# A change to a kernel

A Trainium2 kernel in raw Bass for eight cores. Each change is traced through the code before it is run; then its result is given, and at the end why.

## The inputs

The reference program's inputs, by name, type and shape, before any split over the cores:

~~~text
L0_attn_x: float32 [8, 256, 256]
L0_attn_wq: float32 [256, 2048]
L0_attn_wk: float32 [256, 2048]
L0_attn_wv: float32 [256, 2048]
L0_attn_conv_q: float32 [4, 2048]
L0_attn_conv_k: float32 [4, 2048]
L0_attn_conv_v: float32 [4, 2048]
L0_attn_wfa: float32 [256, 128]
L0_attn_wfb: float32 [128, 16]
L0_attn_wb: float32 [256, 16]
L0_attn_wga: float32 [256, 128]
L0_attn_wgb: float32 [128, 2048]
L0_attn_a_log: float32 [16]
L0_attn_dt_bias: float32 [16]
L0_attn_o_norm_w: float32 [128]
L0_attn_wo: float32 [2048, 256]
L0_attn_ln1_w: float32 [256]
L0_attn_ln2_w: float32 [256]
L0_attn_w_gate: float32 [256, 1024]
L0_attn_w_up: float32 [256, 1024]
L0_attn_w_down: float32 [1024, 256]
L0_ffn_router_w: float32 [256, 8]
L0_ffn_Wa: float32 [8, 256, 128]
L0_ffn_Wb: float32 [8, 128, 256]
~~~

## The kernel

This version passes the check below. Parts that the changes do not touch are left out, as marked.

~~~python
from contextlib import ExitStack
import concourse.bass as bass
from concourse import mybir
F32 = mybir.dt.float32
F32R = mybir.dt.float32r
U32 = mybir.dt.uint32
ALU = mybir.AluOpType
ACT = mybir.ActivationFunctionType
AX = mybir.AxisListType
LOG_EXP = "natural_log_exp_and_others"
SILU = "silu_and_others"
CORES = 8
P = 128
T, D = 256, 256
KT = D // P
TT_ = T // P
H, DH = 16, 128
TAPS = 4
NE, RANK = 8, 128
PAIRS = NE // 2
LOW, INNER = 128, 1024
NM = INNER // P
GM = 3
PER = 2
UNITS = H // PER
CH = PER * TT_
N = CH * P
WSLOTS = 4
OSLOTS = 2
SUB = 32
SUBS = P // SUB
BATCH = 2
# ... lines 33 to 40 stand in the diff
BLOCKS = BATCH * CH * SUBS
SETS = P // BLOCKS
WIDE = SUB // SETS
YSLOTS = 4
EPS = 1e-6
LN_EPS = 1e-5
FAR = -30720.0
def wait(eng, sem, value):
    if value > 0:
        eng.wait_ge(sem, value)
def spread(ap, shape, axis=2):
    return ap.unsqueeze(axis).to_broadcast(shape)
class Semaphores:
    def __init__(self, nc, ctx):
        self.nc, self.all = nc, {}
        ctx.callback(self.release)
    def __call__(self, name):
        if name not in self.all:
            self.all[name] = self.nc.alloc_semaphore(name=name)
        return self.all[name]
    def release(self):
        self.nc.clear_and_free_semaphores(list(self.all.values()))
        self.nc.all_engine_barrier()
class Tiles:
    pass
class Steps:
    def __init__(self, sem):
        self.sem, self.count = sem, 0
    def next(self):
        self.count += 1
        return self.sem, 1
    def wait(self, eng):
        eng.wait_ge(self.sem, self.count)
def three_products(nc, out, left, right, halves, first=True, last=True, right_low=None, **more):
    passes = [(a, b, k) for a, b in ((0, 0), (1, 0), (0, 1)) for k in range(halves)]
    for i, (a, b, k) in enumerate(passes):
        if right_low and (b, k) == (1, 0):
            nc.tensor.wait_ge(*right_low)
        done = nc.tensor.matmul(out, left(a, k), right(b, k), start=(first and i == 0),
                                stop=(last and i == len(passes) - 1), **more)
    return done
def by_chunk(x):
    return x.rearrange("p (c i) -> p c i", c=CH)
def half(ap, second):
    return ap.rearrange("p (b c) i -> p b c i", c=TT_)[:, :, second, :]
def by_tile(bank):
    return bank[:].rearrange("p (t d) -> p t d", t=TT_)
def allocate(nc, ctx):
    def sb(name, shape, dt=F32):
        place[name] = -(-nc.sbuf_base // 32) * 32
        return ctx.enter_context(nc.sbuf_tensor(name, shape, dt))
    def rounded(name, room, at, shape):
        return nc.alloc_sbuf_tensor_at(name, shape, F32R, offset=place[room] + 4 * at)[:]
    place = {}
    g = Tiles()
    g.f_stats = sb("f_stats", [P, TT_, 6])
    g.f_mv = sb("f_mv", [P, TT_, 2])
    g.a_stats = sb("a_stats", [P, TT_, 6])
    g.a_mv = sb("a_mv", [P, TT_, 2])
    g.lnv = sb("lnv", [P, TT_])
# ... lines 101 to 137 left out
    g.q2sum = sb("u_q2sum", [P, UNITS * CH])
# ... lines 139 to 150 left out
    g.after = sb("after", [P, P])
# ... lines 152 to 177 left out
    g.taps = sb("conv_taps", [P, 3 * TAPS, H])
# ... lines 179 to 194 left out
    g.gm = [by_chunk(room[:, i * N:(i + 1) * N]) for i in range(GM)]
# ... lines 196 to 199 left out
    g.Pt = sb("Pt", [P, UNITS, CH, P])
    g.Lt = sb("Lt", [P, UNITS, CH, P])
    g.Kd = sb("Kd", [P, UNITS, PER, DH])
# ... lines 203 to 212 left out
    g.Vn = [by_chunk(x[:]) for x in g.hc]
    g.U = [by_chunk(x[:]) for x in g.conv[0:2]]
    g.St = sb("St", [P, PER, DH])
    g.QS = sb("QS", [P, CH, DH])
    g.O = by_chunk(g.conv[2][:])
    g.OG = g.xnT[:].rearrange("p k t -> p (k t)")
    g.og_parts = [rounded("og_hi", "experts_or_gates", 0, [P, UNITS, N]), rounded("og_lo", "Pt", 0, [P, UNITS, N])]
# ... lines 220 to 229 left out
    g.up_parts = [rounded("up_hi", "Lt", 0, [P, KT, INNER]), rounded("up_lo", low, size, [P, KT, INNER])]
    g.down_parts = [rounded("down_hi", "Lt", size, [P, NM, D]), rounded("down_lo", low, 2 * size, [P, NM, D])]
# ... lines 232 to 238 left out
    g.bank = [ctx.enter_context(nc.psum_tensor(f"bank{i}", [P, N], F32)) for i in range(8)]
# ... lines 240 to 272 left out
def norm_vector(nc, dve, g, S, n, x):
    stats_vector(nc, dve, g, S, n, x, "f", g.f_stats, g.f_mv)
    dve.wait_ge(S("rstd"), n + 1)
    for t in range(TT_):
        nc.vector.tensor_scalar(g.xn[:, t, :], x[:, t, :], g.f_mv[:, t, 0:1], g.rstd[:, t:t + 1], ALU.subtract,
                                ALU.mult).then_inc(S("xn"), 1)
    nc.vector.tensor_tensor(g.q1[:], g.f_mv[:, :, 1], g.rstd[:], ALU.mult).then_inc(*g.v.next())
    g.v.wait(dve)
    nc.vector.tensor_tensor(g.q2[:], g.q1[:], g.rstd[:], ALU.mult).then_inc(*g.v.next())
    g.v.wait(dve)
    nc.vector.tensor_scalar(g.q3[:], g.q2[:], float(D), 1e-24, ALU.mult, ALU.max).then_inc(S("q3"), 1)
def router_vector(nc, dve, g, S, n):
# ... lines 285 to 300 left out
    nc.vector.tensor_tensor(g.diff2[:], g.diff[:], spread(g.rn[:, :], [P, TT_, NE]), ALU.mult
# ... lines 302 to 314 left out
    nc.vector.tensor_tensor(g.chosen[:], g.ex[:], g.hits[:], ALU.mult).then_inc(*g.v.next())
# ... lines 316 to 320 left out
    nc.vector.scalar_tensor_tensor(out=g.comb[:], in0=g.chosen[:], scalar=0.5,
                                   in1=spread(g.rtotal[:, :], [P, TT_, NE]), op0=ALU.mult, op1=ALU.mult
                                   ).then_inc(*g.v.next())
    g.v.wait(dve)
def weigh(nc, dve, g, S, n, e, x, out):
    dve.wait_ge(S("down"), n * NE + e + 1)
    for t in range(TT_):
        if e > 0:
            dve.wait_ge(S("weighed"), (n * NE + e - 1) * TT_ + t + 1)
        nc.vector.scalar_tensor_tensor(
            out=out[:, t, :], in0=down_bank(g, n, e)[:, t * D:(t + 1) * D], scalar=g.comb[:, t, e:e + 1],
            in1=(x if e == 0 else out)[:, t, :], op0=ALU.mult, op1=ALU.add).then_inc(S("weighed"), 1)
# ... lines 333 to 350 left out
def taps_vector(nc, dve, g, S):
    dve.wait_ge(S("conv_T"), 1)
    for c in range(3):
        last = nc.vector.tensor_copy(g.taps[:, c * TAPS:(c + 1) * TAPS, :],
# ... lines 355 to 402 left out
def first_tensor(nc, pe, g, S):
# ... lines 404 to 409 left out
    warm(nc, g, 2)
# ... lines 411 to 420 left out
    def down(p):
        pe.wait_ge(S(f"first_down_in{2 * p}"), 16)
        pe.wait_ge(S("hc"), p + 1)
        for i in range(2):
# ... lines 425 to 430 left out
            last.then_inc(S("down"), 1)
# ... lines 432 to 434 left out
    for p in range(PAIRS):
        if p + 2 < PAIRS:
            up(p + 2)
        down(p)
        if p == 1:
            taps_tensor(nc, pe, g, S)
def second_tensor(nc, pe, g, S):
# ... lines 442 to 447 left out
    warm(nc, g, 7)
# ... lines 449 to 459 left out
    def down(p):
# ... lines 461 to 463 left out
        for i in range(2):
# ... lines 465 to 470 left out
            last.then_inc(S("down"), 1)
# ... lines 472 to 475 left out
    for p in range(PAIRS):
        if p + 2 < PAIRS:
            up(p + 2)
        down(p)
# ... lines 480 to 491 left out
def gates_vector(nc, dve, g, S):
# ... lines 493 to 502 left out
    for t in range(TT_):
        nc.vector.tensor_scalar(g.xn[:, t, :], g.x1[:, t, :], g.a_mv[:, t, 0:1], g.both[:, t:t + 1],
                                ALU.subtract, ALU.mult).then_inc(S("hid"), 1)
    dve.wait_ge(S("rstd2"), 1)
    for t in range(TT_):
        nc.vector.tensor_scalar(g.res[:, t, :], g.x1[:, t, :], g.a_mv[:, t, 0:1], g.rstd2[:, t:t + 1],
                                ALU.subtract, ALU.mult)
# ... lines 510 to 515 left out
    nc.vector.tensor_scalar(g.zb[:], g.bank[4][:, TT_ * H:2 * TT_ * H].rearrange("p (t h) -> p t h", t=TT_), -1.0, 80.0,
                            ALU.mult, ALU.min).then_inc(S("zb"), 1)
# ... lines 518 to 522 left out
    nc.vector.scalar_tensor_tensor(out=g.decay[:].rearrange("p h t -> p t h"), in0=g.softplus[:], scalar=-1.0,
                                   in1=spread(g.ea[:, :], [P, TT_, H], 1), op0=ALU.mult, op1=ALU.mult
                                   ).then_inc(S("g"), 1)
def beta_vector(nc, dve, g, S):
# ... lines 527 to 531 left out
    nc.vector.tensor_scalar(g.neg_eg[:], g.eg[:], -1.0, None, ALU.mult)
# ... lines 533 to 557 left out
def warm(nc, g, products, bank=7):
    for _ in range(products):
        nc.tensor.matmul(g.bank[bank][:, 0:P], g.ident[:], g.ident[:], start=True, stop=True)
# ... lines 561 to 566 left out
def gates_tensor(nc, pe, g, S):
    pe.wait_ge(S("taps_T"), 1)
    warm(nc, g, 18)
# ... lines 570 to 575 left out
    warm(nc, g, 4)
    pe.wait_ge(S("hT"), 1)
    pe.wait_ge(S("small_in"), SMALL_LOADS * 16)
    for w, bank in ((g.wfa, 6), (g.wga, 5)):
# ... lines 580 to 596 left out
def decay_matrix(nc, pe, g, S, u):
# ... lines 598 to 601 left out
    wait(pe, S("Pt"), u - 1)
    bank = g.bank[6 + u % 2]
# ... lines 604 to 611 left out
def turn_inverses(nc, pe, g, S, u):
    pe.wait_ge(S(f"flat_in{u % YSLOTS}"), (u // YSLOTS + 1) * 16)
    wait(pe, S("R1"), u - 1)
    nc.tensor.transpose(turned_bank(g, u)[:, 0:P], g.flat[u % YSLOTS][:].rearrange("p s x -> p (s x)"), g.ident[:]
                        ).then_inc(S("YT"), 1)
def merge_pairs(nc, pe, g, S, a):
    pe.wait_ge(S("TT"), a + 1)
    for c in range(CH):
        for q in (0, 2):
            last = nc.tensor.matmul(g.bank[1][sub(q + 1), c * SUB:(c + 1) * SUB], g.Lt[sub(q), a, c, sub(q + 1)],
                                    g.TT[sub(q), c, sub(0)], start=True, stop=True,
                                    tile_position=(q * SUB, (q + 1) * SUB))
    last.then_inc(S("F"), 1)
def turn_values(nc, pe, g, S, a):
    wait(pe, S("Vn"), a)
    for j in range(CH):
        last = nc.tensor.transpose(g.bank[0][:, j * P:(j + 1) * P], g.vT[:, a, j * P:(j + 1) * P], g.ident[:])
    last.then_inc(S("VT"), 1)
def finish_pairs(nc, pe, g, S, a):
    Y, bM = g.Y[a % YSLOTS], g.bank[1]
    pe.wait_ge(S(f"y_in{a % YSLOTS}"), (a // YSLOTS + 1) * 16 * SUBS)
    pe.wait_ge(S("F1"), a + 1)
    for c in range(CH):
        for q in (0, 2):
            nc.tensor.matmul(bM[sub(q), c * SUB:(c + 1) * SUB], g.F1[sub(q + 1), c, :], Y[sub(q + 1), c, sub(q + 1)],
                             start=True, stop=True, tile_position=((q + 1) * SUB, q * SUB))
        last = nc.tensor.matmul(bM[sub(1), (CH + c) * SUB:(CH + c + 1) * SUB], Y[sub(1), c, sub(1)],
                                g.F1[sub(1), c, :], start=True, stop=True, tile_position=(SUB, SUB))
    last.then_inc(S("X"), 1)
def merge_halves(nc, pe, g, S, a):
    pe.wait_ge(S("merged"), a + 1)
    for c in range(CH):
        last = nc.tensor.matmul(g.bank[1][LOW_HALF, c * 2 * SUB:(c + 1) * 2 * SUB], g.Lt[UP, a, c, LOW_HALF],
                                g.TT[UP, c, :], start=True, stop=True, tile_position=(0, 2 * SUB))
    last.then_inc(S("F'"), 1)
def finish_halves(nc, pe, g, S, a):
    pe.wait_ge(S("F2"), a + 1)
    for c in range(CH):
        last = nc.tensor.matmul(g.bank[1][UP, c * 2 * SUB:(c + 1) * 2 * SUB], g.F2[LOW_HALF, c, :],
                                g.Y[a % YSLOTS][LOW_HALF, c, LOW_HALF], start=True, stop=True,
                                tile_position=(2 * SUB, 0))
    last.then_inc(S("X'"), 1)
def copy_inverses(nc, act, g, S, u):
    act.wait_ge(S("YT"), u + 1)
    wait(act, S("F'"), u)
    act.wait_ge(S("blank"), 1)
    turned = turned_bank(g, u)[:, 0:P].rearrange("p (c i) -> p c i", c=CH)
    nc.scalar.activation(g.TT[sub(1), :, sub(1)], turned[sub(1)], ACT.Copy)
    nc.scalar.activation(g.TT[:, :, sub(0)], turned, ACT.Copy).then_inc(S("TT"), 1)
def copy_pairs(nc, act, g, S, a):
    act.wait_ge(S("F"), a + 1)
    for q in (1, 3):
        last = nc.scalar.activation(g.F1[sub(q)], g.bank[1][sub(q), 0:CH * SUB].rearrange("p (c i) -> p c i", c=CH),
                                    ACT.Copy)
    last.then_inc(S("F1"), 1)
def copy_merged(nc, act, g, S, a):
    act.wait_ge(S("X"), a + 1)
    nc.scalar.activation(g.TT[sub(1), :, sub(0)],
                         g.bank[1][sub(1), CH * SUB:2 * CH * SUB].rearrange("p (c i) -> p c i", c=CH),
                         ACT.Copy, scale=-1.0)
    for q in (2, 0):
        last = nc.scalar.activation(g.Y[a % YSLOTS][sub(q), :, sub(q + 1)],
                                    g.bank[1][sub(q), 0:CH * SUB].rearrange("p (c i) -> p c i", c=CH), ACT.Copy,
                                    scale=-1.0)
        if q == 2:
            last.then_inc(S("merged"), 1)
def copy_lower_half(nc, act, g, S, a):
    act.wait_ge(S("F'"), a + 1)
    nc.scalar.activation(g.F2[LOW_HALF], g.bank[1][LOW_HALF, 0:CH * 2 * SUB].rearrange("p (c i) -> p c i", c=CH),
                         ACT.Copy).then_inc(S("F2"), 1)
def copy_halves(nc, act, g, S, a):
    act.wait_ge(S("X'"), a + 1)
    nc.scalar.activation(g.Y[a % YSLOTS][UP, :, LOW_HALF],
                         g.bank[1][UP, 0:CH * 2 * SUB].rearrange("p (c i) -> p c i", c=CH), ACT.Copy, scale=-1.0
                         ).then_inc(S("Y"), 1)
def cols(u):
    return slice(u * CH, (u + 1) * CH)
# ... lines 689 to 694 stand in the diff
        if step == 0:
            dve.wait_ge(S("tap"), 3 * u + c + 1)
        else:
            dve.wait_ge(S("taps"), taps_done(u, c, step))
        for hh in range(PER):
            at = hh * T
            out = g.conv[c][:, at + s:at + T]
            last = nc.vector.scalar_tensor_tensor(
                out=out, in0=g.bank[c][:, at:at + T - s],
                scalar=g.taps[:, c * TAPS + TAPS - 1 - s, u * PER + hh:u * PER + hh + 1], in1=out, op0=ALU.mult,
                op1=ALU.add)
        last.then_inc(S("taps"), 1)
    def norm_sums(u):
        dve.wait_ge(S("k2"), u + 1)
        nc.vector.tensor_scalar(g.ssq[:, cols(u)], g.k2[:, cols(u)], EPS, None, ALU.add).then_inc(S("ssq"), 1)
    def norm_inverse(u):
        dve.wait_ge(S("ssq"), u + 1)
        nc.vector.reciprocal(g.rk[:, cols(u)], g.ssq[:, cols(u)]).then_inc(*g.v.next())
    def norm_beta(u):
        g.v.wait(dve)
        nc.vector.tensor_tensor(g.cs[:, cols(u)], g.rk[:, cols(u)],
                                g.beta[:].rearrange("p h t -> p (h t)")[:, cols(u)], ALU.mult).then_inc(*g.v.next())
    def lower(u):
        dve.wait_ge(S("KK"), u + 1)
        g.v.wait(dve)
        dve.wait_ge(S("Pt"), u + 1)
        for j in range(CH):
            last = nc.vector.scalar_tensor_tensor(
# ... lines 723 to 733 stand in the diff
        if u == 2:
            beta_vector(nc, dve, g, S)
    for r in range(1, UNITS + 1):
        front, u = r < UNITS, r - 1
        if front:
            tap(r, 0, 0)
        norm_sums(u)
        if front:
            tap(r, 0, 1)
        norm_inverse(u)
        if front:
            tap(r, 0, 2)
        norm_beta(u)
        if front:
            tap(r, 1, 0)
        lower(u)
# ... lines 750 to 757 stand in the diff
                dve.wait_ge(S("taps"), taps_done(r, 2))
                nc.vector.tensor_tensor(g.conv[2][:], g.conv[2][:], g.second[:], ALU.add).then_inc(S("v_sum"), 1)
def front_scalar(nc, act, g, S):
    def tap(u, c):
        act.wait_ge(S("qkv"), 3 * u + c + 1)
        wait(act, S("qkv_silu"), 3 * (u - 1) + c + 1)
        for s, room in ((0, g.conv[c]), (1, g.second))[:TAPS - VECTOR_TAPS[c]]:
            if s:
                act.wait_ge(S("second_blank"), 1)
                wait(act, S("v_sum"), u)
            for hh in range(PER):
                at = hh * T
                last = nc.scalar.activation(room[:, at + s:at + T], g.bank[c][:, at:at + T - s], ACT.Copy,
                                            scale=g.taps[:, c * TAPS + TAPS - 1 - s, u * PER + hh:u * PER + hh + 1])
        last.then_inc(S("tap"), 1)
    def silu(u, c):
        if c < 2:
            act.wait_ge(S("taps"), taps_done(u, c))
        else:
            act.wait_ge(S("v_sum"), u + 1)
        nc.scalar.activation((g.qT, g.kT, g.vT)[c][:, u, :], g.conv[c][:], ACT.Silu).then_inc(S("qkv_silu"), 1)
    def squares(u, bank, ready, room, sums, done):
        act.wait_ge(S(ready), u + 1)
        for j in range(CH):
            last = nc.scalar.activation(room[:, j, :], bank[:, j * P:(j + 1) * P], ACT.Square,
                                        accum_out=sums[:, u * CH + j:u * CH + j + 1])
        last.then_inc(S(done), 1)
    def keys(u):
        act.wait_ge(S("Pt"), u + 1)
        for i in range(PER):
            j = i * TT_
            last = nc.scalar.activation(g.Kd[:, u, i, :], g.bank[3][:, j * P:(j + 1) * P], ACT.Copy,
                                        scale=g.Pt[:, u, j, P - 1:P])
        last.then_inc(S("Kd"), 1)
    def decays(u):
        act.wait_ge(S("D"), u + 1)
        nc.scalar.activation(g.Pt[:, u], by_chunk(g.bank[6 + u % 2][:]), ACT.Exp).then_inc(S("Pt"), 1)
    def square_room(u):
        return by_chunk(g.gT[:, u, :]) if u < UNITS - 1 else by_chunk(g.conv[2][:])
    def gate(u):
        act.wait_ge(S("gate"), u + 1)
        wait(act, S("q2s"), u + (u < UNITS - 1))
        nc.scalar.activation(g.gT[:, u, :], g.bank[7][:], ACT.Silu).then_inc(S("gT"), 1)
    act.wait_ge(S("taps_T"), 1)
    tap(0, 0)
    gate_functions(nc, act, g, S)
    tap(0, 1)
    act.wait_ge(S("sums"), 1)
    nc.scalar.activation(g.eg[:], g.bank[4][:, P:P + H * TT_], ACT.Exp).then_inc(S("eg"), 1)
    tap(0, 2)
    for u in range(UNITS):
        decays(u)
    nc.scalar.preload_act_table_set(SILU)
    act.wait_ge(S("down"), NE)
    for c in range(2):
        silu(0, c)
    for r in range(1, UNITS + 1):
# ... lines 815 to 843 stand in the diff
        wait(pe, S("taps"), taps_done(u - 1, c))
        for hh in range(PER):
            for k in range(KT):
                last = nc.tensor.matmul(g.bank[c][:, hh * T:(hh + 1) * T],
                                        g.wqkv[:, u % WSLOTS, c, k, hh * DH:(hh + 1) * DH], g.hT[:, k, :],
                                        start=(k == 0), stop=(k == KT - 1))
        last.then_inc(S("qkv"), 1)
    def turn(u, bank, x, name):
        for j in range(CH):
            last = nc.tensor.transpose(bank[:, j * P:(j + 1) * P], x[:, u, j * P:(j + 1) * P], g.ident[:])
        last.then_inc(S(name), 1)
    def products(u, bank, x, name):
        for j in range(CH):
            at = slice(j * P, (j + 1) * P)
            last = nc.tensor.matmul(bank[:, at], g.kT[:, u, at], x[:, u, at], start=True, stop=True)
        last.then_inc(S(name), 1)
    def gate(u):
        wait(pe, S("gT"), u)
        for hh in range(PER):
            last = nc.tensor.matmul(g.bank[7][:, hh * T:(hh + 1) * T], g.wgb[:, u % WSLOTS, hh * DH:(hh + 1) * DH],
                                    g.gateT[:], start=True, stop=True)
        last.then_inc(S("gate"), 1)
    project(0, 0)
    gate_products(nc, pe, g, S)
    project(0, 1)
    decay_sums(nc, pe, g, S)
    project(0, 2)
    for u in range(UNITS):
        decay_matrix(nc, pe, g, S, u)
    for r in range(1, UNITS + 1):
        front, u = r < UNITS, r - 1
        if front:
            project(r, 0)
        if r == 1:
            project(r, 1)
# ... lines 879 to 893 stand in the diff
        if u == 0:
# ... lines 895 to 918 stand in the diff
    return 2 * sum(SHARE[:z + 1])
def pool_steps(z):
    return 2 * sum(SUB - 1 - x for x in SHARE[:z + 1])
def invert(eng, ops, own, outer, g, S, z, j):
    Lb, Y = g.Lb[lb_slot(z)], g.Yb[:, z]
    if j == 0:
        eng.wait_ge(S(f"lb_in{lb_slot(z)}"), (z // 3 + 1) * 16 * SETS)
    elif j == SHARE[z]:
        eng.wait_ge(S("vector_inv"), vector_steps(z))
    width = j // SETS + 1
    shape = [P, width, SUB - 1 - j]
    terms = outer[:, 0:shape[1] * shape[2]].rearrange("b (x i) -> b x i", x=width)
    wait(eng, own.sem, own.count)
    ops.tensor_tensor(terms, spread(Lb[:, j, j + 1:], shape, 1), spread(Y[:, 0:width, j], shape), ALU.mult
                      ).then_inc(*own.next())
    own.wait(eng)
    ops.tensor_tensor(Y[:, 0:width, j + 1:], Y[:, 0:width, j + 1:], terms, ALU.subtract).then_inc(*own.next())
SPLIT_UNITS = UNITS - 2
def back_vector(nc, dve, g, S):
    turns = [(z, j) for z in range(BATCHES) for j in range(SHARE[z])]
    steps = Steps(S("vector_inv"))
    def some_steps(r, part):
        if r < len(ROUND_STEPS):
            for _ in range(min(ROUND_STEPS[r][part], len(turns))):
                invert(dve, nc.vector, steps, g.outer[1], g, S, *turns.pop(0))
    def add_projected(p, hh):
        dve.wait_ge(S("proj"), p * PER + hh + 1)
        dve.wait_ge(S("fo"), p + 1)
        wait(dve, S("added"), p * PER + hh)
        for t in range(TT_):
            j = hh * TT_ + t
            last = nc.vector.scalar_tensor_tensor(
                out=g.res[:, t, :], in0=g.bank[6 + hh][:, t * D:(t + 1) * D],
                scalar=g.fo[:, p * CH + j:p * CH + j + 1], in1=g.res[:, t, :], op0=ALU.mult, op1=ALU.add)
            if t == TT_ - 1 or (p, hh) == (UNITS - 1, PER - 1):
                last.then_inc(S("added"), 1)
    for r in range(UNITS + 3):
        a, b, o, p = r, r - 1, r - 2, r - 3
        if 0 <= b < UNITS:
            dve.wait_ge(S("W0"), b + 1)
            wait(dve, S("Om"), b - 1)
            nc.vector.tensor_tensor(half(g.U[b % 2], 0), half(by_chunk(g.bank[2][:]), 0),
                                    spread(g.cs[:, cols(b)].rearrange("p (b c) -> p b c", c=TT_)[:, :, 0],
                                           [P, PER, DH]), ALU.mult).then_inc(S("U0"), 1)
        if p >= UNITS - 2:
            add_projected(p, 0)
        some_steps(r, 0)
        if a < UNITS:
            dve.wait_ge(S("VT"), a + 1)
            dve.wait_ge(S("nk"), 1)
            wait(dve, S("W1"), a - 1)
            nc.vector.tensor_tensor(g.Vn[a % 2], by_chunk(g.bank[0][:]),
                                    spread(g.nk[:, cols(a)], [P, CH, DH]), ALU.mult).then_inc(S("Vn"), 1)
        some_steps(r, 1)
        if 0 <= o < UNITS:
            dve.wait_ge(S("OT"), o + 1)
            dve.wait_ge(S("gT"), o + 1)
            if o == UNITS - 1:
                dve.wait_ge(S("proj"), o * PER)
            nc.vector.scalar_tensor_tensor(out=g.bank[5][:] if o < SPLIT_UNITS else g.OG, in0=g.bank[5][:],
                                           scalar=g.onorm[:, 0:1], in1=g.gT[:, o, :], op0=ALU.mult, op1=ALU.mult
                                           ).then_inc(S("OG"), 1)
        if 0 <= p < UNITS - 2:
            add_projected(p, 0)
        if 0 <= b < UNITS:
            dve.wait_ge(S("KS"), b + 1)
            for j in (1, 3):
                last = nc.vector.scalar_tensor_tensor(
                    out=g.Vn[b % 2][:, j, :], in0=g.bank[3][:, j * DH:(j + 1) * DH],
                    scalar=g.neg_eg[:, b * CH + j:b * CH + j + 1], in1=g.Vn[b % 2][:, j, :], op0=ALU.mult, op1=ALU.add)
            last.then_inc(S("R1"), 1)
        if 0 <= o < SPLIT_UNITS:
            dve.wait_ge(S("split_high"), 2 * o + 1)
            nc.vector.tensor_tensor(g.og_parts[1][:, o, :], g.bank[5][:], g.og_parts[0][:, o, :].bitcast(F32), ALU.subtract
                                    ).then_inc(S("split_low"), 1)
        if 0 <= b < UNITS:
            dve.wait_ge(S("W1"), b + 1)
            nc.vector.tensor_tensor(half(g.U[b % 2], 1), half(by_chunk(g.bank[2][:]), 1),
                                    spread(g.cs[:, cols(b)].rearrange("p (b c) -> p b c", c=TT_)[:, :, 1],
                                           [P, PER, DH]), ALU.mult).then_inc(S("U1"), 1)
        if 0 <= o < UNITS:
            dve.wait_ge(S("so"), o + 1)
            dve.wait_ge(S("cq"), 1)
            nc.vector.scalar_tensor_tensor(out=g.eo[:, cols(o)], in0=g.so[:, cols(o)], scalar=1.0 / DH,
# ... lines 1003 to 1009 stand in the diff
        if 0 <= o < SPLIT_UNITS:
            dve.wait_ge(S("split_high"), 2 * o + 2)
            nc.vector.tensor_tensor(g.wo_lo[:, o % OSLOTS], g.wo[:, o % OSLOTS], g.wo_hi[:, o].bitcast(F32), ALU.subtract
                                    ).then_inc(S("split_low"), 1)
        if 0 <= b < UNITS:
            dve.wait_ge(S("Om"), b + 1)
            dve.wait_ge(S("QSo"), b + 1)
            wait(dve, S("OT"), b)
            wait(dve, S("so"), b)
# ... lines 1019 to 1025 stand in the diff
    nc.scalar.activation(g.nk[:], g.lnk[:], ACT.Exp, scale=0.5).then_inc(S("nk"), 1)
def back_scalar(nc, act, g, S):
    for r in range(1, UNITS + 2):
        a, b, o = r, r - 1, r - 2
        if a < UNITS:
            copy_pairs(nc, act, g, S, a)
        if a < UNITS:
            copy_merged(nc, act, g, S, a)
        if 0 <= b < UNITS:
            act.wait_ge(S("S"), b + 1)
            nc.scalar.activation(g.St[:], half(by_chunk(g.bank[2][:]), 1), ACT.Copy).then_inc(S("St"), 1)
        if a < UNITS:
            copy_lower_half(nc, act, g, S, a)
        if 0 <= o < SPLIT_UNITS:
            act.wait_ge(S("OG"), o + 1)
            nc.scalar.activation(g.og_parts[0][:, o, :], g.bank[5][:], ACT.Copy).then_inc(S("split_high"), 1)
        if 0 <= o < UNITS:
            act.wait_ge(S("O"), o + 1)
            for j in range(CH):
                last = nc.scalar.activation(g.vT[:, o, j * P:(j + 1) * P], g.O[:, j, :], ACT.Square,
                                            accum_out=g.so[:, o * CH + j:o * CH + j + 1])
            last.then_inc(S("so"), 1)
        if 0 <= b < UNITS:
            act.wait_ge(S("QSm"), b + 1)
            wait(act, S("O"), b)
            act.wait_ge(S("QS_blank"), 1)
            for j in (1, 3):
                last = nc.scalar.activation(g.QS[:, j, :], g.bank[4][:, j * DH:(j + 1) * DH], ACT.Copy,
                                            scale=g.eg[:, b * CH + j:b * CH + j + 1])
            last.then_inc(S("QSo"), 1)
        if a < UNITS:
            copy_halves(nc, act, g, S, a)
        if 0 <= o < SPLIT_UNITS:
            act.wait_ge(S(f"wo_in{o % OSLOTS}"), (o // OSLOTS + 1) * 16)
            nc.scalar.activation(g.wo_hi[:, o], g.wo[:, o % OSLOTS], ACT.Copy).then_inc(S("split_high"), 1)
        if a + 1 < UNITS:
            copy_inverses(nc, act, g, S, a + 1)
        if 0 <= o < UNITS:
            act.wait_ge(S("eo"), o + 1)
            nc.scalar.activation(g.lno[:, cols(o)], g.eo[:, cols(o)], ACT.Ln).then_inc(*g.a.next())
            g.a.wait(act)
            nc.scalar.activation(g.fo[:, cols(o)], g.lno[:, cols(o)], ACT.Exp, scale=-0.5).then_inc(S("fo"), 1)
def back_tensor(nc, pe, g, S):
    bW, bS, bO = g.bank[2], g.bank[3], g.bank[4]
    def project(o, hh, tiles=range(TT_)):
        pe.wait_ge(S(f"wo_in{o % OSLOTS}"), (o // OSLOTS + 1) * 16)
        pe.wait_ge(S("OG"), o + 1)
        wait(pe, S("added"), (o - 1) * PER + hh + 1 if o else 0)
        if o == 0:
            pe.wait_ge(S("gT"), UNITS)
            pe.wait_ge(S("QK"), UNITS)
        if o < SPLIT_UNITS:
            pe.wait_ge(S("split_low"), 2 * o + 2)
        for t in tiles:
            j = hh * TT_ + t
            out = g.bank[6 + hh][:, t * D:(t + 1) * D]
            if o < SPLIT_UNITS:
                last = three_products(nc, out, lambda part, k: g.og_parts[part][:, o, j * P:(j + 1) * P],
                                      lambda part, k: (g.wo_hi[:, o], g.wo_lo[:, o % OSLOTS])[part][:, hh, :], 1)
            else:
# ... lines 1086 to 1089 left out
    def turn_next(a):
        turn_values(nc, pe, g, S, a)
        turn_inverses(nc, pe, g, S, a)
    pe.wait_ge(S("Kd"), UNITS)
    turn_next(1)
    for r in range(1, UNITS + 2):
# ... lines 1096 to 1101 left out
            wait(pe, S("U1"), b)
            for j in (0, 2):
                last = nc.tensor.matmul(bW[:, j * DH:(j + 1) * DH], Yb[:, j, :], Vn[:, j, :], start=True, stop=True)
            last.then_inc(S("W0"), 1)
        if merge:
            merge_pairs(nc, pe, g, S, a)
        if write:
            project(p, 0)
        elif merge:
            warm(nc, g, 3)
        if read:
            pe.wait_ge(S("O"), o + 1)
            wait(pe, S("OG"), o)
            for j in range(CH):
                last = nc.tensor.transpose(g.bank[5][:, j * P:(j + 1) * P], g.O[:, j, :], g.ident[:])
            last.then_inc(S("OT"), 1)
        if merge:
            finish_pairs(nc, pe, g, S, a)
        if carry:
            pe.wait_ge(S("U0"), b + 1)
            for i, j in enumerate((0, 2)):
                last = nc.tensor.matmul(bW[:, (j + 1) * DH:(j + 2) * DH], g.Kd[:, b, i, :], U[:, j, :], start=True,
                                        stop=True)
            last.then_inc(S("S"), 1)
        if write:
            project(p, 1, [0])
        elif merge:
            warm(nc, g, 2)
        if merge:
            merge_halves(nc, pe, g, S, a)
        if carry:
            pe.wait_ge(S("St"), b + 1)
            wait(pe, S("R1"), b)
            wait(pe, S("O"), b)
            if b == 0:
                pe.wait_ge(S("q2s"), UNITS)
            for x, bank, sem in ((g.kT, bS, "KS"), (g.qT, bO, "QSm")):
                for i, j in enumerate((1, 3)):
                    last = nc.tensor.matmul(bank[:, j * DH:(j + 1) * DH], x[:, b, j * P:(j + 1) * P], g.St[:, i, :],
                                            start=True, stop=True)
                last.then_inc(S(sem), 1)
        if merge:
            finish_halves(nc, pe, g, S, a)
        if carry:
            pe.wait_ge(S("R1"), b + 1)
            for j in (1, 3):
                last = nc.tensor.matmul(bW[:, j * DH:(j + 1) * DH], Yb[:, j, :], Vn[:, j, :], start=True, stop=True)
            last.then_inc(S("W1"), 1)
        if a + 1 < UNITS:
            turn_next(a + 1)
        if write:
            project(p, 1, [1])
        if r == UNITS + 1:
            warm(nc, g, 4, 0)
        if o >= UNITS - 2:
            project(o, 0)
        if o == UNITS - 1:
            project(o, 1)
        if not write and merge:
            warm(nc, g, 2)
# ... lines 1162 to 1169 stand in the diff
        if r == UNITS:
            project(o, 1)
def mlp_vector(nc, dve, g, S):
    dve.wait_ge(S("rms2"), 1)
    for t in range(TT_):
        last = nc.vector.tensor_scalar(g.xn[:, t, :], g.res[:, t, :], g.rms2[:, t:t + 1], None, ALU.mult)
    last.then_inc(S("h2"), 1)
    nc.vector.tensor_tensor(g.x2[:], g.x1[:], g.res[:], ALU.add).then_inc(S("x12"), 1)
    for k in range(KT):
        dve.wait_ge(S("h2T"), k + 1)
        nc.vector.scalar_tensor_tensor(out=g.h_parts[1][:, k, :], in0=g.bank[(0, 6)[k]][:, 0:T],
                                       scalar=g.ln2[:, k:k + 1], in1=g.h_parts[0][:, k, :].bitcast(F32), op0=ALU.mult, op1=ALU.subtract
                                       ).then_inc(S("h2_lo"), 1)
    for p in range(NM // 2):
        dve.wait_ge(S("silu"), p + 1)
        dve.wait_ge(S("mup"), p + 1)
        nc.vector.tensor_tensor(g.act_m[p % 2][:], g.bank[3 + p % 2][:], g.act_g[p % 2][:], ALU.mult
                                ).then_inc(S("act_m"), 1)
        dve.wait_ge(S("act_hi"), p + 1)
        wait(dve, S("mdown"), p - 1)
        nc.vector.tensor_tensor(g.act_lo[p % 2], g.act_m[p % 2][:], g.act_hi[p % 2].bitcast(F32), ALU.subtract
                                ).then_inc(S("act_lo"), 1)
    dve.wait_ge(S("mdown"), NM // 2)
    dve.wait_ge(S("x12"), 1)
    nc.vector.tensor_tensor(g.x2[:], g.x2[:], by_tile(g.bank[5]), ALU.add).then_inc(S("x2"), 1)
    dve.wait_ge(S("x2"), 1)
def mlp_scalar(nc, act, g, S):
    for t in range(TT_):
        act.wait_ge(S("added"), UNITS * PER + t)
        last = nc.scalar.activation(g.act_g[0][:, t * D:(t + 1) * D], g.res[:, t, :], ACT.Square,
                                    accum_out=g.ms[:, t:t + 1])
    last.then_inc(S("ms"), 1)
    act.wait_ge(S("ms"), 1)
    nc.scalar.activation(g.lnm[:], g.ms[:], ACT.Ln, scale=1.0 / D, bias=EPS).then_inc(*g.a.next())
    g.a.wait(act)
    nc.scalar.activation(g.rms2[:], g.lnm[:], ACT.Exp, scale=-0.5).then_inc(S("rms2"), 1)
    nc.scalar.preload_act_table_set(SILU)
    act.wait_ge(S("h2x"), 1)
    for k in range(KT):
        nc.scalar.activation(g.h_parts[0][:, k, :], g.bank[(0, 6)[k]][:, 0:T], ACT.Copy, scale=g.ln2[:, k:k + 1]
                             ).then_inc(S("h2T"), 1)
    for p in range(NM // 2 + 1):
        if p < NM // 2:
            act.wait_ge(S("mgate"), p + 1)
            wait(act, S("act_m"), p - 1)
            nc.scalar.activation(g.act_g[p % 2][:], g.bank[1 + p % 2][:], ACT.Silu).then_inc(S("silu"), 1)
        if p > 0:
            act.wait_ge(S("act_m"), p)
            wait(act, S("mdown"), p - 2)
            nc.scalar.activation(g.act_hi[(p - 1) % 2], g.act_m[(p - 1) % 2][:], ACT.Copy).then_inc(S("act_hi"), 1)
    nc.scalar.preload_act_table_set(LOG_EXP)
def mlp_tensor(nc, pe, g, S):
    warm(nc, g, 4, 0)
    pe.wait_ge(S("added"), UNITS * PER + TT_ - 1)
    warm(nc, g, 7)
    pe.wait_ge(S("h2"), 1)
    for k in range(KT):
        for t in range(TT_):
            last = nc.tensor.transpose(g.bank[(0, 6)[k]][:, t * P:(t + 1) * P], g.xn[:, t, k * P:(k + 1) * P], g.ident[:])
    last.then_inc(S("h2x"), 1)
    warm(nc, g, 3)
    pe.wait_ge(S("h2T"), KT)
    def up(p):
        for w, bank, sem, used in ((g.gate_parts, 1, "mgate", "silu"), (g.up_parts, 3, "mup", "act_m")):
# ... lines 1234 to 1261 left out
    warm(nc, g, 15)
# ... lines 1263 to 1277 left out
def program(nc, d):
    with ExitStack() as ctx:
        S = Semaphores(nc, ctx)
# ... lines 1281 to 1285 left out
        def _(sp):
# ... lines 1287 to 1321 left out
            def blocks_out(u):
                sp.wait_ge(S("Lt"), u + 1)
                for s in range(SUBS):
                    sp.dma_start(Ld[u // BATCH, s, u % BATCH].rearrange("c r x -> r c x"),
                                 g.Lt[s * SUB:(s + 1) * SUB, u, :, s * SUB:(s + 1) * SUB]
# ... lines 1327 to 1351 left out
            def load_next_front(u):
                sp.wait_ge(S("qkv"), 3 * (u - WSLOTS) + 3)
                load_front(u)
                sp.wait_ge(S("gate"), u - WSLOTS + 1)
# ... lines 1356 to 1395 left out
        def _(pool):
# ... lines 1397 to 1423 left out
            def masked_decays(u):
                wait(pool, S("D"), u - GM + 1)
                nc.gpsimd.tensor_tensor(g.gm[u % GM], spread(g.upto[:, :], [P, CH, P], 1),
                                        spread(g.decay[:].rearrange("p h t -> p (h t)")[:, cols(u)], [P, CH, P]),
                                        ALU.mult).then_inc(S("gm"), 1)
            def sum_v(u):
                pool.wait_ge(S("taps"), taps_done(u, 2))
                nc.gpsimd.tensor_tensor(g.conv[2][:], g.conv[2][:], g.second[:], ALU.add).then_inc(S("v_sum"), 1)
            pool.wait_ge(S("down"), NE)
# ... lines 1433 to 1438 left out
            turns = [(z, j) for z in range(BATCHES) for j in range(SHARE[z], SUB - 1)]
# ... lines 1440 to 1461 left out
        def _(act):
# ... lines 1463 to 1465 left out
            nc.scalar.preload_act_table_set(LOG_EXP)
# ... lines 1467 to 1473 left out
        def _(pe):
            pe.wait_ge(S("masks"), 1)
            warm(nc, g, 14)
# ... lines 1477 to 1512 left out
~~~

## The check

Each version is built for the chip and then run in the instruction-level simulator with its race detector on. The run must end, and the outputs must be finite and agree with the reference within bounds. A version can fail by a data race, a semaphore race, a deadlock, NaN or inf, wrong values, a read of memory that it has not written, or a refusal by the build. The simulator fills memory that was never written with NaN and refuses most reads of bytes that still belong to an earlier tile.

## Change 1, to the kernel above

~~~diff
--- before.py
+++ after.py
@@ -33,8 +33,8 @@
 BATCHES = UNITS // BATCH
 POOL_SUMS = 6
 INVERT_STEPS = (6, 10, 10)
-SHARE = (0, 0, 9, 11)
-ROUND_STEPS = ((2, 7, 0, 0), (0, 3, 2, 2), (0, 1, 3, 0))
+SHARE = (0, 0, 10, 11)
+ROUND_STEPS = ((6, 4, 0, 0), (0, 3, 2, 1), (0, 1, 3, 1))
 FAR_BATCH = 2
 PIECES = 8
 PIECE = KT * INNER // PIECES
@@ -689,6 +689,11 @@
 VECTOR_TAPS = (3, 3, 2)
 def taps_done(u, c, steps=None):
     return u * sum(VECTOR_TAPS) + sum(VECTOR_TAPS[:c]) + (VECTOR_TAPS[c] if steps is None else steps)
+def scores(nc, dve, g, S, u):
+    dve.wait_ge(S("KQ"), u + 1)
+    dve.wait_ge(S("Kd"), u + 1)
+    dve.wait_ge(S("Lt"), u + 1)
+    nc.vector.tensor_tensor(g.Pt[:, u], by_chunk(g.bank[6][:]), g.Pt[:, u], ALU.mult).then_inc(S("QK"), 1)
 def front_vector(nc, dve, g, S):
     def tap(u, c, step):
         s = step + TAPS - VECTOR_TAPS[c]
@@ -723,11 +728,6 @@
                 out=g.Lt[:, u, j, :], in0=g.bank[5][:, j * P:(j + 1) * P], scalar=g.cs[:, u * CH + j:u * CH + j + 1],
                 in1=g.Pt[:, u, j, :], op0=ALU.mult, op1=ALU.mult)
         last.then_inc(S("Lt"), 1)
-    def scores(u):
-        dve.wait_ge(S("KQ"), u + 1)
-        dve.wait_ge(S("Kd"), u + 1)
-        dve.wait_ge(S("Lt"), u + 1)
-        nc.vector.tensor_tensor(g.Pt[:, u], by_chunk(g.bank[6][:]), g.Pt[:, u], ALU.mult).then_inc(S("QK"), 1)
     steps = [(0, c, step) for c in range(3) for step in range(VECTOR_TAPS[c])]
     for u in range(UNITS):
         tap(*steps[u])
@@ -750,8 +750,7 @@
         if front:
             tap(r, 1, 1)
             tap(r, 1, 2)
-        scores(u)
-        if front:
+            scores(nc, dve, g, S, u)
             tap(r, 2, 0)
             tap(r, 2, 1)
             if r >= POOL_SUMS:
@@ -815,29 +814,32 @@
         front, u = r < UNITS, r - 1
         if front:
             tap(r, 0)
+        if not front:
+            copy_inverses(nc, act, g, S, 0)
         squares(u, g.bank[3], "KT", g.Lt[:, u], g.k2, "k2")
         if front:
             tap(r, 1)
-        else:
-            copy_inverses(nc, act, g, S, 0)
-        keys(u)
-        silu(u, 2)
-        if front:
+            keys(u)
+            silu(u, 2)
             silu(r, 0)
-        else:
-            copy_pairs(nc, act, g, S, 0)
-            gate(u)
-            key_lengths(nc, act, g, S)
-            copy_merged(nc, act, g, S, 0)
-        act.wait_ge(S("down"), NE)
-        squares(u, g.bank[4], "QT", square_room(u), g.q2sum, "q2s")
-        if front:
+            act.wait_ge(S("down"), NE)
+            squares(u, g.bank[4], "QT", square_room(u), g.q2sum, "q2s")
             tap(r, 2)
             silu(r, 1)
             gate(u)
+    u = UNITS - 1
+    copy_pairs(nc, act, g, S, 0)
+    silu(u, 2)
+    gate(u)
+    copy_merged(nc, act, g, S, 0)
+    nc.scalar.preload_act_table_set(LOG_EXP)
     copy_lower_half(nc, act, g, S, 0)
+    key_lengths(nc, act, g, S)
     copy_halves(nc, act, g, S, 0)
     copy_inverses(nc, act, g, S, 1)
+    keys(u)
+    act.wait_ge(S("down"), NE)
+    squares(u, g.bank[4], "QT", square_room(u), g.q2sum, "q2s")
 def front_tensor(nc, pe, g, S):
     def project(u, c):
         pe.wait_ge(S(f"unit_in{u % WSLOTS}"), (u // WSLOTS + 1) * 64)
@@ -879,15 +881,17 @@
         wait(pe, S("k2"), u)
         wait(pe, S("Kd"), u)
         if not front:
-            warm(nc, g, 7, 3)
+            warm(nc, g, 6, 3)
+            pe.wait_ge(S("taps"), taps_done(UNITS - 1, 1))
+            turn_inverses(nc, pe, g, S, 0)
         pe.wait_ge(S("qkv_silu"), 3 * u + 2)
         turn(u, g.bank[3], g.kT, "KT")
         wait(pe, S("Lt"), u)
         products(u, g.bank[5], g.kT, "KK")
         if not front:
+            merge_pairs(nc, pe, g, S, 0)
             gate(u)
-            pe.wait_ge(S("taps"), taps_done(UNITS - 1, 1))
-            turn_inverses(nc, pe, g, S, 0)
+            finish_pairs(nc, pe, g, S, 0)
         if front and r > 1:
             project(r, 1)
         wait(pe, S("q2s"), u)
@@ -895,24 +899,19 @@
             pe.wait_ge(S("eg"), 1)
         turn(u, g.bank[4], g.qT, "QT")
         if not front:
-            merge_pairs(nc, pe, g, S, 0)
+            turn_values(nc, pe, g, S, 0)
+            merge_halves(nc, pe, g, S, 0)
         wait(pe, S("QK"), u)
         if u == 0:
             pe.wait_ge(S("Pt"), UNITS)
         products(u, g.bank[6], g.qT, "KQ")
-        if not front:
-            turn_values(nc, pe, g, S, 0)
-            finish_pairs(nc, pe, g, S, 0)
         if front:
             project(r, 2)
         if front:
             gate(u)
+    finish_halves(nc, pe, g, S, 0)
     pe.wait_ge(S("taps"), taps_done(UNITS - 1, 2))
-    warm(nc, g, 8, 2)
-    merge_halves(nc, pe, g, S, 0)
-    warm(nc, g, 3, 2)
-    finish_halves(nc, pe, g, S, 0)
-    warm(nc, g, 3, 2)
+    warm(nc, g, 4, 2)
 def lb_slot(z):
     return z % 3
 def vector_steps(z):
@@ -1003,7 +1002,8 @@
                                            in1=g.cq[:, cols(o)], op0=ALU.mult, op1=ALU.add).then_inc(S("eo"), 1)
         if 0 <= p < UNITS:
             add_projected(p, 1)
-        if r == 0:
+        if r == 1:
+            scores(nc, dve, g, S, UNITS - 1)
             dve.wait_ge(S("q2s"), UNITS)
             nc.vector.tensor_scalar(g.cq[:], g.q2sum[:], EPS, float(DH) * EPS, ALU.add, ALU.mult).then_inc(S("cq"), 1)
         some_steps(r, 2)
@@ -1019,7 +1019,6 @@
             nc.vector.tensor_tensor(g.O, by_chunk(g.bank[4][:]), g.QS[:], ALU.add).then_inc(S("O"), 1)
         some_steps(r, 3)
 def key_lengths(nc, act, g, S):
-    nc.scalar.preload_act_table_set(LOG_EXP)
     act.wait_ge(S("ssq"), UNITS)
     nc.scalar.activation(g.lnk[:], g.ssq[:], ACT.Ln).then_inc(*g.a.next())
     g.a.wait(act)
@@ -1162,8 +1161,7 @@
         if carry:
             pe.wait_ge(S("U1"), b + 1)
             pe.wait_ge(S("QSo"), b + 1)
-            if b == 0:
-                pe.wait_ge(S("QK"), UNITS)
+            pe.wait_ge(S("QK"), b + 1)
             for j in range(CH):
                 last = nc.tensor.matmul(bO[:, j * DH:(j + 1) * DH], g.Pt[:, b, j, :], U[:, j, :], start=True, stop=True)
             last.then_inc(S("Om"), 1)
~~~

### Trace

1. Hunks in order.
- Constants: `SHARE[2]` 9→10; `ROUND_STEPS` re-dealt.
- `scores` becomes a module function with the same body: reads bank 6, rewrites `Pt[:, u]`, increments `QK`.
- `front_vector`: `scores` runs only under `front`, so for u = 0..6.
- `front_scalar`: last-round work moves. `copy_inverses(0)` precedes `squares` into `k2`. After the loop come `copy_pairs`, `silu(7,2)`, `gate(7)`, `copy_merged`, table preload, `copy_lower_half`, `key_lengths`, `copy_halves`, `copy_inverses(1)`, then `keys(7)` and the `q2s` squares.
- `front_tensor`: `turn_inverses(0)` moves before the `KT` turn; `merge_pairs`, `finish_pairs`, `turn_values`, `merge_halves`, `finish_halves` interleave with `KK`, gate, `QT`, `KQ`. Banks 0, 1, 3, 4, 5, 6, 7.
- `back_vector`: `scores(7)` and `cq` at r == 1 instead of `cq` at r == 0.
- `key_lengths` loses its preload; the caller does it.
- `back_tensor`: `QK` wait is now `b + 1` in every round.

2. Constants. UNITS = 16 // 2 = 8, BATCHES = 4. Vector turns are 10 + 11 = 21. `ROUND_STEPS` sums to 10 + 6 + 5 = 21, so every turn is issued. Pool starts z = 2 at j = 10 and waits `vector_inv` >= `vector_steps(2)` = 2·(0+0+10) = 20, which is what ten `invert` calls at two increments each give. Width for j = 9 is 9//4 + 1 = 3, with 22 columns, 66 terms; j = 10 was already used for z = 3. The counts agree.

3. `scores(7)` on the Vector queue at r = 1. Question: can an earlier reader or overwriter get at bank 6 or `Pt[:, 7]` first? `project` with o == 0 holds `pe.wait_ge(S("QK"), UNITS)` before writing bank 6, so the later read is protected. `Pt[:, 7]` as a matmul operand is read at b = 7 behind `QK` >= 8. For b = 0 the wait is `QK` >= 1, met by the first front call. Its own waits, `KQ` >= 8, `Kd` >= 8, `Lt` >= 8, need front TensorE and ScalarE work only. Closed, provided `Kd` reaches 8.

4. `cq` at r = 1. It is first used when o = 0, which is r = 2, behind `dve.wait_ge(S("cq"), 1)`. That order holds.

5. `front_tensor`, last round (u = 7, r = 8). `turn_inverses(0)` waits `flat_in0` >= 16 and now stands before `KT` and `KK` of unit 7, hence before `Lt` reaches 8. Batch 0 covers units 0 and 1, and `SHARE[0]` = 0 leaves its steps to Pool. Whether the SP queue places `blocks_out(7)` before the flat load lies in lines left out, so nothing is concluded there.

6. Banks 0 and 1 in that round. `pe.wait_ge(S("taps"), taps_done(UNITS - 1, 1))` covers the Vector taps on banks 0 and 1 for unit 7. The ScalarE reads of those banks finish before too, because step 0 of each Vector tap waits on `tap`. `merge_pairs(0)` waits `TT` >= 1; `turn_values(0)` is queued behind it. Those writes are ordered after their readers.

7. The pair exchange between TensorE and ScalarE, by hand. `copy_inverses(0)` gets `YT` = 1 and gives `TT` = 1. `squares` needs `KT` = 8, issued right after `turn_inverses(0)`; `k2` reaches 8. `merge_pairs(0)` gives `F` = 1, `copy_pairs` gives `F1` = 1, and `finish_pairs` follows TensorE's `gate(7)`, which needs `gT` >= 7, met in round 7. `silu(7,2)` needs `v_sum` >= 8. ScalarE `gate(7)` needs `gate` = 8 and `q2s` >= 7, both available. `finish_pairs` also needs `y_in0`, whose DMA is not printed. Then `X` = 1 lets `copy_merged` run and `merged` = 1.

8. Next: TensorE `turn` to bank 4 needs `q2s` >= 7, met. `merge_halves` needs `merged` = 1, and it writes the upper quadrants of bank 1 while `copy_merged` may still read `sub(0)`. The Trainium skill's PSUM page says that different quadrants of one bank may be accessed at once, so that overlap is allowed. `copy_lower_half` gives `F2`; `KQ` for unit 7 needs `QK` >= 7, given by `scores(6)`. `key_lengths` needs `ssq` >= 8, which Vector gives after `k2` = 8. `finish_halves` gives `X'` = 1, and `copy_halves` completes.

9. ScalarE then reaches `copy_inverses(nc, act, g, S, 1)`. Its first line is `act.wait_ge(S("YT"), u + 1)`, here `YT` >= 2. Question: who makes the second increment? `YT` is incremented by `turn_inverses`. The front calls it once, with unit 0. Unit 1 is turned by `turn_next(1)` in `back_tensor`.

10. `back_tensor` prints, unchanged by the diff, `pe.wait_ge(S("Kd"), UNITS)` and, immediately after, `turn_next(1)`. So TensorE issues the transpose of unit 1 only when `Kd` >= 8. `Kd` is incremented once per `keys(u)`. The front loop calls `keys(u)` only under `if front`, r = 1..7, u = 0..6: seven increments. The eighth is `keys(u)` with u = 7, which now stands directly after `copy_inverses(nc, act, g, S, 1)` on the ScalarE queue.

11. The cycle: ScalarE waits `YT` >= 2 (value 1) before it can run `keys(7)`; TensorE waits `Kd` >= 8 (value 7) before it can run `turn_inverses(1)`. The waiting engines are in-order instruction streams: the Trainium skill's TensorE page limits reordering to LDWEIGHTS pulled ahead of matmuls and calls ScalarE strict FIFO. In the old order `keys(u)` for unit 7 ran before `copy_pairs`, long before `copy_inverses(1)`, so the same TensorE wait was met. No printed line breaks the new cycle.

12. Other engines. Vector can run r = 0 (`VT` = 1, `nk` = 1 are given), but at r = 1 its `scores(7)` wants `Kd` >= 8, and before that `Vn` for a = 1 wants `VT` >= 2 from `turn_next(1)`. It stalls as well and supplies neither missing increment.

13. Weighing. The SP ordering in step 5 is uncertain and, if bad, would also be a hang. The cycle in steps 9 to 11 follows from printed lines on any schedule that reaches it. No unordered access was found in the printed work ahead of it. The forecast is a deadlock between ScalarE at `YT` >= 2 and TensorE at `Kd` >= 8.

Verdict before the run: it deadlocks (chance of passing: 3 in 100).

### Result

The version deadlocked.

~~~text
DeadlockException: Deadlock detected!
simulate(): machine quiescent with 6 timeline(s) still parked — deadlock:
  Core 0: PE waits for ACT, ACT waits for PE.
  Core 0: PE is stuck at I-3148 (EventSemaphore, just before kernel.py:628): Kd (Sem192) is 7 and must be >= 8. ACT I-2267 (Activation, kernel.py:788) would add 1, but comes 4 instructions after I-2262, where ACT is stuck.
  Core 0: ACT is stuck at I-2262 (EventSemaphore, just before kernel.py:659): YT (Sem241) is 1 and must be >= 2. PE I-3154 (Matmult, kernel.py:615) would add 1, but comes 5 instructions after I-3148, where PE is stuck; 6 more instructions would add to it.
  Core 0: PL is stuck at I-723 (EventSemaphore, just before kernel.py:931): vector_inv (Sem152) is 20 and must be >= 42. DVE I-1426 (TensorTensor, kernel.py:931) would add 1, but comes 4 instructions after I-1420, where DVE is stuck; 21 more instructions would add to it.
  Core 0: SP is stuck at I-258 (DMACopy, kernel.py:1344): W1 (Sem128) is 0 and must be >= 1. PE I-3208 (Matmult, kernel.py:1147) would add 1, but comes 51 instructions after I-3148, where PE is stuck; 7 more instructions would add to it.
  Core 0: DVE is stuck at I-1420 (TensorTensor, kernel.py:959): W0 (Sem197) is 0 and must be >= 1. PE I-3158 (Matmult, kernel.py:1103) would add 1, but comes 8 instructions after I-3148, where PE is stuck; 7 more instructions would add to it.
~~~

## Trying a fix

Steps 9 to 11 found this fault: PE holds at `Kd` 7 of 8, ACT at `YT` 1 of 2. A repair can run `keys(7)` before `copy_inverses(1)`; dropping the `Kd` wait would remove the guard for the bank 3 reads.

~~~diff
--- before.py
+++ after.py
@@ -837,6 +837,6 @@
     key_lengths(nc, act, g, S)
     copy_halves(nc, act, g, S, 0)
+    keys(u)
     copy_inverses(nc, act, g, S, 1)
-    keys(u)
     act.wait_ge(S("down"), NE)
     squares(u, g.bank[4], "QT", square_room(u), g.q2sum, "q2s")
~~~

With `keys(u)` first, its waits need only front work, so `Kd` reaches 8, PE turns unit 1 and `YT` reaches 2. `copy_inverses(1)` still follows `copy_halves(0)`, so bank 1 stays protected by `TT`. The final squares need only `QT` and `down`, and `q2s` is awaited later. No count changes. The risk is a fault in left-out lines or in the late `scores(7)` that the deadlock hid; the printed waits order that work. Chance of passing: 88 in 100.

The patched version passed the check.

The run confirms that the new order breaks the cycle, and no second fault showed in the check; the patched version was not run on a chip. The patch cures the fault and gives up only the place of `keys(7)` behind `copy_inverses(1)`. The try's "would remove the guard for the bank 3 reads" guesses in part at `turned_bank`, which is left out. For the printed `KS` writes, the `St` wait also orders them after `keys(7)`, so the printed lines do not show that the `Kd` wait is their only guard.

## Why change 1 failed

An in-order engine cannot give an increment that stands behind a wait whose own increment depends on it. Before the change the last `keys(u)` preceded `copy_pairs`, so the unchanged `Kd` wait in `back_tensor` was met. The Trainium skill's TensorE page calls ScalarE strict FIFO and lets TensorE pull only LDWEIGHTS ahead, so a chip would hang too (not run).

The trace in hindsight. Steps 9 to 11 decided it.

Step 3 is false in "`Lt` >= 8, need front TensorE and ScalarE work only": `lower` increments `Lt` on Vector. Step 1's "Banks 0, 1, 3, 4, 5, 6, 7" omits bank 2, used by `warm(nc, g, 4, 2)`. Step 12 named true later waits; DVE stops earlier, at `W0` >= 1.

The left-out SP order of step 5 and the unprinted load in step 7 are settled for this run: `YT` reached 1, and PE passed `finish_pairs`, so `flat_in0` and `y_in0` arrived. The patched version keeps that order.

To carry over. When a change reorders one engine's queue, check for each wait it now places before a moved increment whether the engine that would satisfy that wait first needs the moved increment, directly or through other engines.
